# A change to a kernel

A Trainium2 kernel in raw Bass. Each change is traced through the code before it is run; then its result is given, and at the end why.

## The inputs

From the reference program:

~~~python
kernel_name = 'mk_seq_preln_d1_jaxref_r8_6cd500'
~~~

The reference program's inputs, by name, type and shape:

~~~text
L0_attn_x: float32 [4, 512, 256]
L0_attn_Wq: float32 [256, 256]
L0_attn_Wk: float32 [256, 256]
L0_attn_Wv: float32 [256, 256]
L0_attn_Wo: float32 [256, 256]
L0_attn_lq1: float32 [8]
L0_attn_lk1: float32 [8]
L0_attn_lq2: float32 [8]
L0_attn_lk2: float32 [8]
L0_ffn_router_weight: float32 [16, 256]
L0_ffn_e_bias: float32 [16]
L0_ffn_w_up: float32 [16, 256, 128]
L0_ffn_w_down: float32 [16, 128, 256]
L0_ffn_shared_up: float32 [256, 512]
L0_ffn_shared_down: float32 [512, 256]
~~~

## The kernel

This version passes the check below. Parts that the changes do not touch are left out, as marked.

~~~python
import math
from contextlib import ExitStack
from collections import namedtuple
import concourse.bass as bass
from concourse import mybir
F32 = mybir.dt.float32
F32R = mybir.dt.float32r
BF16 = mybir.dt.bfloat16
ALU = mybir.AluOpType
ACT = mybir.ActivationFunctionType
AX = mybir.AxisListType
P = 128
# ... lines 13 to 23 left out
def allocator(nc, stack, where, block=""):
    def tensor(name, shape, dt=F32):
        where[name] = stack.enter_context(nc.sbuf_tensor(block + name, list(shape), dt))
# ... lines 27 to 29 left out
    def sems(names):
        for name in names.split():
            where[name] = stack.enter_context(nc.semaphore(block + name))
    return tensor, banks, sems
def chained(eng, semaphore, base=0):
    count = [0]
    def link(ins):
        count[0] += 1
        ins.then_inc(semaphore, 1)
        eng.wait_ge(semaphore, base + count[0])
    link.count = count
    return link
def stand(eng, passed):
    eng.sem_inc(passed, 1)
# ... lines 44 to 55 left out
        for dst, at, low in ((S.q, 4 * b + m, 2), (S.k, 4 * b + D.KC + m, 1)):
# ... lines 57 to 75 left out
def load_v(sp, K, S, i, j):
    sp.dma_start(K.v_ring[:, j].rearrange("p t h w -> p (t h w)"),
                 S.v[bass.ds(i, 1)].rearrange("g p w -> (g p) w")).then_inc(K.v_loaded[j], 16)
STEP_LOADS = 1 + 4
def project(nc, D, K, S):
    B, T, E, TB, KC, G, HD, VD, VW = D.B, D.T, D.E, D.TB, D.KC, D.G, D.HD, D.VD, D.VW
    made = {}
    with ExitStack() as st:
        tensor, banks, sems = allocator(nc, st, made, "project_")
# ... lines 85 to 103 left out
        x_loaded = [st.enter_context(nc.semaphore(f"x_loaded{n}")) for n in range(TB + B - 1)]
        sems("passed lam_loaded eps_set ident_set ones_set masks_set rings_set w_high w_low table_in dve_step var_ready "
             "std_ready xn_ready xT_turned xTh_ready xTl_ready qk_done v_done ph_ready pl_ready "
             "v_copied lam_dot lam_exped")
        M = named(made)
# ... lines 109 to 132 left out
        def _(act):
# ... lines 134 to 144 left out
            def turned_high(b):
                act.wait_ge(M.xT_turned, b + 2)
                act.wait_ge(M.v_done, b + 1)
                for c in range(KC):
                    act.copy(entry(M.xT_h, KC * (b % 2) + c), M.ps_t[c][:, :]).then_inc(M.xTh_ready, 1)
# ... lines 150 to 165 left out
            for n, v in enumerate((S.lq1, S.lk1, S.lq2, S.lk2)):
                act.dma_start(M.lam_in[:, n, :], v.partition_broadcast(P)).then_inc(M.lam_loaded, 16)
# ... lines 168 to 180 left out
        def _(pool):
# ... lines 182 to 184 left out
            pool.sem_inc(M.xTl_ready, KC)
# ... lines 186 to 192 left out
            def low(n):
                high_half = M.w_h[:, n] if n < 3 else K.wo_h[:, :, :]
                low_half = M.w_l[:, n] if n < 3 else K.wo_l[:, :, :]
                pool.wait_ge(M.w_high, n + 1)
                pool.tensor_tensor(low_half, M.w_raw[:, n], high_half.bitcast(F32),
                                   ALU.subtract).then_inc(M.w_low, 1)
# ... lines 199 to 215 left out
        def _(dve):
            def x_tile(b, t):
                return entry(M.x, b * TB + t)
            def norm(b):
# ... lines 220 to 232 left out
                for t in range(TB):
                    dve.tensor_scalar(M.xn[:, t, :], x_tile(b, t), M.mv[:, t, 0:1],
                                      M.rstd[:, t:t + 1], ALU.subtract, ALU.mult).then_inc(M.xn_ready, 1)
            def turned_low(b):
                for c in range(KC):
                    dve.wait_ge(M.xTh_ready, KC * b + c + 1)
                    at = KC * (b % 2) + c
                    dve.tensor_tensor(entry(M.xT_l, at), M.ps_t[c][:, :], entry(M.xT_h, at).bitcast(F32),
                                      ALU.subtract).then_inc(M.xTl_ready, 1)
            def parts_low(b):
                for c in range(4):
                    dve.wait_ge(M.ph_ready, 4 * b + c + 1)
                    dve.scalar_tensor_tensor(entry(K.part_l, 4 * b + c), M.ps_qk[c][:, :],
                                             D.SCALE if c < KC else 1.0,
                                             entry(K.part_h, 4 * b + c).bitcast(F32), ALU.mult,
                                             ALU.subtract).then_inc(M.pl_ready, 1)
# ... lines 249 to 261 left out
            dve.tensor_reduce(M.lam_sum[:, :], M.lam_pr[:, :, :], AX.X, ALU.add).then_inc(M.lam_dot, 1)
            dve.wait_ge(M.lam_exped, 1)
            link(dve.tensor_tensor(K.neg_lam[:, :], M.lam_exp[:, 1:2], M.lam_exp[:, 0:1], ALU.subtract))
            link(dve.tensor_scalar(K.neg_lam[:, :], K.neg_lam[:, :], -LAMBDA_INIT, None, ALU.add))
        @block.tensor
        def _(pe):
            pe.wait_ge(M.ident_set, 2)
            def turn(b):
                pe.wait_ge(M.xTl_ready, KC * b + KC)
                for t in range(TB):
                    pe.wait_ge(M.xn_ready, TB * b + t + 1)
                    for c in range(KC):
                        ins = pe.transpose(M.ps_t[c][:, t * P:(t + 1) * P],
                                           M.xn[:, t, c * P:(c + 1) * P], K.ident[:, :])
                ins.then_inc(M.xT_turned, 1)
            def queries_keys(b, j):
                pe.wait_ge(M.xTl_ready, KC * b + 2 * KC)
                pe.wait_ge(M.pl_ready, 4 * b + 4)
                for part in range(4):
                    n, m = part // KC, part % KC
                    if m == 0:
                        pe.wait_ge(M.w_low, n + 1)
                    for c in range(KC):
                        ins = matmul3(pe, M.ps_qk[part][:, :],
# ... lines 286 to 288 left out
                    ins.then_inc(M.qk_done, 1)
            def values(b, j):
                pe.wait_ge(M.w_low, 3)
                pe.wait_ge(M.v_copied, 4 * b + 4)
                for t in range(TB):
                    for c in range(KC):
                        ins = matmul3(pe, M.ps_v[t // 2][:, (t % 2) * E:(t % 2 + 1) * E],
# ... lines 296 to 298 left out
                ins.then_inc(M.v_done, 1)
# ... lines 300 to 306 left out
            with pe.Fori(0, B // 2 - 1) as r:
                pair(2 * r)
            pair(B - 2, last=True)
def mix_tensors(D, tensor):
    H = D.G * 2 * D.TB
    tensor("square", [P, H, D.VD])
# ... lines 313 to 315 left out
    tensor("normed", [P, D.TB, D.E])
# ... lines 317 to 320 left out
def heads_T(K, low, c):
    return K.q_ring[:, 0, 2 * low + c, :]
def rows_T(K, b, low, c):
    return K.q_ring[:, bass.ds(1 + b % 2, 1), 2 * low + c, :].rearrange("p o t -> p (o t)")
def square(pool, D, K, M, b):
    heads = entries(K.attn, b * D.G, D.G).rearrange("p g (x d) -> p (g x) d", d=D.VD)
    pool.tensor_tensor(M.square[:, :, :], heads, heads, ALU.mult).then_inc(K.squared, 1)
def head_spread(act, D, K, M, b):
    act.wait_ge(K.mean_ready, b + 1)
    act.activation(M.head_std[:, :], M.mean_sq[:, :], ACT.Sqrt, bias=K.eps_col[:, 0:1],
                   scale=1.0 / D.VD).then_inc(K.head_std_ready, 1)
# ... lines 332 to 335 left out
def spread(act, D, K, M, b):
    act.wait_ge(K.var_ready, b + 1)
    act.activation(M.std[:, :], M.mv[:, :, 1], ACT.Sqrt, bias=K.eps_col[:, 0:1]
                   ).then_inc(K.std_ready, 1)
def rows_high(act, D, K, M, b):
    act.wait_ge(K.rows_turned, b + 2)
    for c in range(D.KC):
        act.copy(rows_T(K, b, 0, c), M.ps_t[c][:, :]).then_inc(K.xTh_ready, 1)
# ... lines 344 to 354 stand in the diff
    for t in range(D.TB):
        dve.tensor_tensor(M.normed[:, t, :].rearrange("p (g h d) -> p g h d", g=D.G, d=D.VD),
                          heads[:, :, t], scale[:, :, t].unsqueeze(3).to_broadcast([P, D.G, 2, D.VD]),
                          ALU.mult).then_inc(K.heads_normed, 1)
def heads_low(dve, D, K, M, b):
    for c in range(D.KC):
        dve.wait_ge(K.aTh_ready, D.KC * b + c + 1)
# ... lines 362 to 373 stand in the diff
        dve.bn_stats(M.stats[:, t, :], entry(K.x_sb, b * D.TB + t)).then_inc(K.dve_step, 1)
    dve.wait_ge(K.dve_step, base + 2 + D.TB)
    stand(dve, M.passed)
    for t in range(D.TB):
        dve.bn_aggr(M.mv[:, t, :], M.stats[:, t, :]).then_inc(
            K.var_ready if t == D.TB - 1 else K.dve_step, 1)
def norm_rows(dve, D, K, M, b):
    dve.wait_ge(K.std_ready, b + 1)
    dve.reciprocal(M.rstd[:, :], M.std[:, :]).then_inc(K.dve_step, 1)
    dve.wait_ge(K.dve_step, D.MIX_STEPS * b + 4 + 2 * D.TB)
    dve.wait_ge(K.heads_turned, b + 1)
    for t in range(D.TB):
        dve.tensor_scalar(M.normed[:, t, :], entry(K.x_sb, b * D.TB + t), M.mv[:, t, 0:1],
                          M.rstd[:, t:t + 1], ALU.subtract, ALU.mult).then_inc(K.rows_normed, 1)
def rows_low(dve, D, K, M, b):
    for c in range(D.KC):
        dve.wait_ge(K.xTh_ready, D.KC * b + c + 1)
        dve.tensor_tensor(rows_T(K, b, 1, c), M.ps_t[c][:, :], rows_T(K, b, 0, c).bitcast(F32),
                          ALU.subtract).then_inc(K.xTl_ready, 1)
def turn_heads(pe, D, K, M, b):
    pe.wait_ge(K.heads_normed, D.TB * b + D.TB)
    pe.wait_ge(K.y_ready, 2 * b + 2)
# ... lines 396 to 399 left out
def turn(pe, D, K, M, semaphore):
    for c in range(D.KC):
        for t in range(D.TB):
            ins = pe.transpose(M.ps_t[c][:, t * P:(t + 1) * P],
                               M.normed[:, t, c * P:(c + 1) * P], K.ident[:, :])
    ins.then_inc(semaphore, 1)
def project_heads(pe, D, K, M, b):
    pe.wait_ge(K.aTl_ready, D.KC * b + D.KC)
    pe.wait_ge(K.comb_copied, b + 1)
    for t in range(D.TB):
        for c in range(D.KC):
            ins = matmul3(pe, M.ps_x[t // 2][:, (t % 2) * D.E:(t % 2 + 1) * D.E],
                          [heads_T(K, low, c)[:, t * P:(t + 1) * P] for low in range(2)],
                          [w[:, c, :] for w in (K.wo_h, K.wo_l)],
                          start=c == 0, stop=c == D.KC - 1)
    ins.then_inc(K.projected, 1)
def attend(nc, D, K, S):
    T, TB, VD, VW, SH, ROWS, HD, STEPS = D.T, D.TB, D.VD, D.VW, D.SH, D.ROWS, D.HD, D.STEPS
    RING, E, KC, NS, NX = D.RING, D.E, D.KC, D.NS, D.NX
    ROUNDS = STEPS // RING
    made = {}
    with ExitStack() as st:
        tensor, banks, sems = allocator(nc, st, made, "attend_")
        tensor("weights", [P, 2, 2 * E])
# ... lines 424 to 428 left out
        tensor("first", [P, TB, 2, VD])
# ... lines 430 to 432 left out
        made["ps_s"] = st.enter_context(nc.psum_tensor("ps_s", [P, 2, 2, 512], F32))
        banks("ps_m", 2)
        made["ps_t"] = made["ps_x"] = made["ps_m"]
# ... lines 436 to 440 left out
        sems("passed pv_zeroed s_filled exp_done max_filled max_read max_step max_halves m_turned "
             "m_copied weights_high weights_low cut_done pv_stage pv_copied out_turned acc_stored recip_step recip_ready parts_ready mixed")
        M = named(made)
# ... lines 444 to 450 left out
        WEIGHT_ROUNDS = NX // RING
# ... lines 452 to 456 left out
        def _(sp):
            def load_weights(n, j):
                sp.wait_ge(M.weights_low, n + 1)
                up, down = M.weights[:, j % 2, 0:E], M.weights[:, j % 2, E:2 * E]
                if isinstance(n, int):
                    sources = S.shared_up[:, n * P:(n + 1) * P], S.shared_down[n * P:(n + 1) * P, :]
                else:
                    e = bass.ds(n - NS, 1)
                    sources = (S.w_up[e].rearrange("o a i -> (o a) i"), S.w_down[e].rearrange("o i e -> (o i) e"))
                sp.dma_start(up.rearrange("p (c i) -> p c i", c=KC), sources[0].rearrange("(c p) i -> p c i", p=P)
                             ).then_inc(weights_loaded[j % 2], 16)
                sp.dma_start(down, sources[1]).then_inc(weights_loaded[j % 2], 16)
            def load_max(i, j):
                sp.wait_ge(M.m_copied, i + 1)
                for s in range(SH):
# ... lines 472 to 477 stand in the diff
                    load_v(sp, K, S, i + RING - 1, (j - 1) % RING)
                if not (last and j == RING - 1):
                    load_max(i + 1, (j + 1) % RING)
                if weights:
                    load_weights(i, j)
                if not last:
                    sp.wait_ge(M.s_filled, CHUNKS * i + CHUNKS)
                    load_kq(sp, D, K, S, i + RING, j)
            for j in range(RING):
                step(j, j)
                if j + 1 < D.B - STORED_EARLY + 1:
                    store_parts(sp, D, K, S, STORED_EARLY + j)
            sp.wait_ge(K.parts_stored, PARTS_STORED * D.B)
            with sp.Fori(1, WEIGHT_ROUNDS) as r:
                for j in range(RING):
                    step(r * RING + j, j)
            with sp.Fori(WEIGHT_ROUNDS, ROUNDS - 1) as r:
                for j in range(RING):
                    step(r * RING + j, j, weights=False)
            for j in range(RING):
# ... lines 498 to 500 left out
                sp.dma_start(K.x_sb[:, j * TB:(j + 1) * TB, :], S.x[j].rearrange("(t p) e -> p t e", p=P)
                             ).then_inc(K.x_loaded, 16)
        @block.gpsimd
        def _(pool):
            pool.sem_inc(M.weights_low, 2)
            pool.sem_inc(K.y_ready, 4)
            pool.sem_inc(K.comb_copied, 1)
            pool.sem_inc(K.rows_turned, 1)
            def split_low(n, j):
                at = entry(K.ffn_h, n), entry(K.ffn_l, n)
                pool.wait_ge(M.weights_high, n + 1)
                pool.tensor_tensor(at[1], M.weights[:, j % 2, :], at[0].bitcast(F32), ALU.subtract
                                   ).then_inc(M.weights_low, 1)
            def cut(view):
                pool.affine_select(out=view, in_=view, pattern=[[0, SH], [1, P]], compare_op=ALU.is_ge,
                                   fill=0.0, base=0, channel_multiplier=-1).then_inc(M.cut_done, 1)
            def mix(i, j):
# ... lines 518 to 520 left out
                for n, o in enumerate((M.first, M.second)):
                    pool.tensor_tensor(o[:, :, :, :], pv[:, :, :, n, 0:VD],
                                       M.recip[:, j % 2, :, :, n].unsqueeze(3).to_broadcast([P, TB, 2, VD]),
                                       ALU.mult).then_inc(M.parts_ready, 1)
                pool.wait_ge(M.parts_ready, 2 * i + 2)
                pool.tensor_tensor(entry(K.attn, i), M.first[:, :, :, :].rearrange("p t h d -> p (t h d)"),
                                   M.second[:, :, :, :].rearrange("p t h d -> p (t h d)"), ALU.add
                                   ).then_inc(M.mixed, 1)
            def step(i, j, first=False, weights=True):
                pool.wait_ge(M.exp_done, CHUNKS * i + 2 + 2)
                stand(pool, M.passed)
                cut(M.probs[:, 0:2].rearrange("p u n q -> p (u n) q")[:, :, 0:P])
                pool.wait_ge(M.exp_done, CHUNKS * i + 4 + 2)
                stand(pool, M.passed)
# ... lines 535 to 538 left out
                stand(pool, M.passed)
                halves = M.probs[:, 4].rearrange("p n (a q) -> p (n a) q", a=2)
                cut(halves[:, :, 0:P])
                if not first:
# ... lines 543 to 545 left out
            for j in range(RING):
                step(j, j, first=j == 0)
            with pool.Fori(1, WEIGHT_ROUNDS) as r:
                for j in range(RING):
                    step(r * RING + j, j)
            with pool.Fori(WEIGHT_ROUNDS, ROUNDS - 1) as r:
# ... lines 552 to 559 left out
        def _(act):
# ... lines 561 to 579 left out
            def step(i, j, first=False, last=False, weights=True):
                exp(i, 0, (CHUNKS * j) % 2)
                if not first:
# ... lines 583 to 592 left out
                if last and j == 1:
                    head_spread(act, D, K, M, 0)
# ... lines 595 to 598 left out
            for j in range(RING):
                step(j, j, first=j == 0)
            with act.Fori(1, WEIGHT_ROUNDS) as r:
# ... lines 602 to 604 left out
            with act.Fori(WEIGHT_ROUNDS, ROUNDS - 1) as r:
# ... lines 606 to 612 left out
        def _(dve):
# ... lines 614 to 616 left out
            def reduce(i, j, f, first=False):
                tile, heads = FILLS[f]
                if f == 0 and not first:
# ... lines 620 to 625 left out
            def halves(i, first=False):
                dve.wait_ge(M.max_read, NF * i + NF + 2)
                if not first:
# ... lines 629 to 631 left out
                dve.tensor_tensor(M.neg_max2[:, :, 1, :], M.neg_max[:, :, :],
                                  M.neg_max2[:, :, 0, :].bitcast(F32), ALU.subtract
                                  ).then_inc(M.max_halves, 1)
            def store(i, j):
# ... lines 636 to 643 left out
                dve.reciprocal(r.rearrange("p t h two -> p t (h two)"), M.sums_pv[:, j % 2, :, :, VD]
                               ).then_inc(M.recip_step, 1)
                dve.wait_ge(M.recip_step, i + 1)
                odd = r.rearrange("p t h two -> p (t h) two")[:, :, 1]
                dve.tensor_scalar(odd, odd, K.neg_lam[:, 0:1], None, ALU.mult).then_inc(M.recip_ready, 1)
# ... lines 649 to 654 stand in the diff
                        reduce(i + 2, (j + 2) % RING, f)
                    if f == 3 and not first:
                        store(i - 1, (j - 1) % RING)
                if ahead:
                    halves(i + 2)
                if last and j == 1:
                    mean_square(dve, D, K, M, 0)
                if last and j == 2:
# ... lines 663 to 668 stand in the diff
                    reduce(i, i, f, first=i == 0)
                halves(i, first=i == 0)
            for j in range(RING):
                step(j, j, first=j == 0)
            with dve.Fori(1, ROUNDS - 1) as r:
# ... lines 674 to 680 left out
        def _(pe):
# ... lines 682 to 684 left out
            def scores(i, j, u):
# ... lines 686 to 689 left out
                for n, s, kb, col in chunk(u):
                    q0 = kb * P
                    ins = pe.matmul(M.ps_s[:, parity, n, col:col + T - q0],
                                    K.k_ring[:, j, q0:q0 + P], K.q_ring[:, j, s, q0:T],
                                    start=True, stop=True)
                ins.then_inc(M.s_filled, 1)
# ... lines 696 to 707 left out
            def turn_max(i):
                pe.wait_ge(M.max_halves, i + 1)
                for t in range(TB):
                    ins = pe.transpose(M.ps_turn[0][0:2 * SH, t * P:(t + 1) * P],
                                       M.neg_max2[:, t].bitcast(F32).rearrange("p h s -> p (h s)"),
                                       K.ident[:, :])
                ins.then_inc(M.m_turned, 1)
            def pv(i, j, stage, tiles=None):
# ... lines 716 to 719 left out
                for kb in tiles or ((0,), (1, 3), (2,))[stage]:
                    for s in range(SH):
                        u = {0: s // 2, 1: 2 + s // 2, 2: 4, 3: 2 + s // 2}[kb]
                        n, _, _, col = [c for c in chunk(u) if c[1] == s and c[2] == kb][0]
                        ins = pe.matmul(M.ps_pv[0][32 * s:32 * s + VW, kb * P:T],
# ... lines 725 to 727 left out
                if kb != 1:
                    ins.then_inc(M.pv_stage, 1)
            def turn_out(i):
                pe.wait_ge(M.pv_copied, i + 2)
                for t in range(TB):
                    ins = pe.transpose(M.ps_turn[0][:, t * P:(t + 1) * P],
                                       M.pv_copy[:, t * P:(t + 1) * P], K.ident[:, :])
                ins.then_inc(M.out_turned, 1)
            def step(i, j, first=False, last=False):
# ... lines 737 to 745 left out
                if not first:
# ... lines 747 to 755 left out
                if not first:
# ... lines 757 to 783 left out
            for j in range(RING):
                step(j, j, first=j == 0)
            with pe.Fori(1, ROUNDS - 1) as r:
# ... lines 787 to 795 left out
            turn_out(STEPS - 1)
def experts(nc, D, K, S):
    B, T, E, TB, KC, G, VD, NE, NX, NS = D.B, D.T, D.E, D.TB, D.KC, D.G, D.VD, D.NE, D.NX, D.NS
    GS = NE // GROUPS
    made = {}
# ... lines 801 to 814 stand in the diff
        tensor("top_val", [P, TB])
        tensor("top_key", [P, TB, NE])
        tensor("first_hot", [P, TB, NE])
        tensor("second_hot", [P, TB, NE])
        tensor("order", [P, NE])
        tensor("comb", [P, TB, NE])
        tensor("relu", [P, 2, T])
        tensor("act", [P, 2, T])
        made["act_h"], made["act_l"] = K.k_ring[:, 0:2, :], K.k_ring[:, 2:4, :]
        tensor("weight", [P, 4, T])
        tensor("outT", [P, KC, T])
        tensor("y", [P, 2, 2, E])
        banks("ps_h", 2)
        banks("ps_o", KC)
# ... lines 829 to 835 stand in the diff
        def later(what, b, n, last):
            if n < NX:
# ... lines 838 to 848 stand in the diff
                sp.wait_ge(M.comb_stored, 16 * b + 32)
                stand(sp, M.passed)
            def load_weight(b, e):
                sp.wait_ge(M.weighted, NE * b + e + 1)
                sp.dma_start(M.weight[:, e % 4, :],
                             S.comb[e:e + 1, bass.ds(b * T, T)].rearrange("o t -> (o t)").partition_broadcast(P)
                             ).then_inc(weight_loaded[e % 4], 16)
            def store_out(b, pair):
                sp.wait_ge(K.y_ready, 2 * b + pair + 1 + 4)
                sp.dma_start(S.out.rearrange("b (t p) e -> p (b t) e", p=P)[:, bass.ds(b * TB + 2 * pair, 2), :],
                             M.y[:, pair]).then_inc(M.y_stored, 16)
            store_comb(0)
            def batch(b, first=False, last=False):
                for e in range(NE):
                    load_weight(b, e)
                    if e == 4 and not first:
                        store_out(b - 1, 0)
                        store_out(b - 1, 1)
                if not last:
                    store_comb(b + 1)
            batch(0, first=True)
            with sp.Fori(1, B - 1) as b:
                batch(b)
            batch(B - 1, last=True)
            store_out(B - 1, 0)
            store_out(B - 1, 1)
            sp.wait_ge(M.y_stored, 16 * 2 * B + 16)
        @block.gpsimd
        def _(pool):
            pool.sem_inc(M.weighted, 4)
# ... lines 879 to 881 left out
            pool.sem_inc(M.relu_done, 2)
            pool.sem_inc(M.out_copied, KC)
            def weigh(b, n):
                e = n - NS
                k = NX * b + n
                pool.wait_ge(M.relu_done, k + 1 + 2)
                pool.wait_ge(weight_loaded[e % 4], 16 * ((NE // 4) * b + e // 4 + 1))
                pool.wait_ge(M.low_done, k + 1)
                pool.tensor_tensor(M.act[:, n % 2, :], M.relu[:, n % 2, :], M.weight[:, e % 4, :],
                                   ALU.mult).then_inc(M.weighted, 1)
            pool.memset(M.rw_h[:, :, :].bitcast(F32), 0.0).then_inc(M.rw_zeroed, 1)
# ... lines 893 to 906 stand in the diff
        def _(act):
            act.sem_inc(M.low_done, 2)
            act.sem_inc(M.down_done, 2)
            act.sem_inc(M.act_done, 2)
            act.sem_inc(M.out_turned, 2)
            def copy_logits(b):
                act.wait_ge(M.logits_done, b + 1)
                act.copy(M.logitsT[:, :], M.ps_x[0][0:NE, :]).then_inc(M.logits_copied, 1)
            def score(b):
                act.wait_ge(M.logits_turned, b + 1)
                act.activation(M.score[:, :, :].rearrange("p t e -> p (t e)"),
                               M.ps_x[1][:, 0:TB * NE], ACT.Sigmoid).then_inc(M.scored, 1)
            def copy_comb(b):
                act.wait_ge(M.comb_turned, b + 2)
                act.wait_ge(M.comb_stored, 16 * b + 16)
                act.copy(M.combT[:, :], M.ps_x[0][0:NE, :]).then_inc(K.comb_copied, 1)
            def relu(b, n):
                k = NX * b + n
                act.wait_ge(M.up_done, k + 1)
                act.wait_ge(M.act_done, k + 1)
                act.activation(M.relu[:, n % 2, :], M.ps_h[n % 2][:, :], ACT.Relu).then_inc(M.relu_done, 1)
            def high(b, n):
                k = NX * b + n
                act.wait_ge(M.act_done, k + 1 + 2)
                act.wait_ge(M.down_done, k + 1)
                act.copy(M.act_h[:, n % 2, :], M.act[:, n % 2, :]).then_inc(M.high_done, 1)
            def copy_out(b):
                act.wait_ge(M.down_done, NX * b + NX + 2)
                act.wait_ge(M.out_turned, 2 * b + 2)
# ... lines 936 to 946 stand in the diff
            def batch(b, first=False, last=False):
                for n in range(NX):
                    later(relu, b, n + 2, last)
# ... lines 950 to 969 stand in the diff
            with act.Fori(1, B - 1) as b:
                batch(b)
            batch(B - 1, last=True)
        @block.vector
        def _(dve):
            STEPS = D.MIX_STEPS
            def over(x, n):
                return x[:, :].unsqueeze(2).to_broadcast([P, TB, n])
            def top(link, vals, n, hot):
# ... lines 979 to 981 left out
                link(dve.tensor_tensor(key, key, M.order[:, 0:n].unsqueeze(1).to_broadcast([P, TB, n]), ALU.mult))
                link(dve.tensor_reduce(M.top_val[:, :], key, AX.X, ALU.max))
                link(dve.tensor_tensor(hot, key, over(M.top_val, n), ALU.is_equal))
            def top_one(link, vals, n, hot):
                top(link, vals, n, hot)
                link(dve.scalar_tensor_tensor(vals, hot, FAR, vals, ALU.mult, ALU.add))
            def top_other(link, vals, n, hot, both):
                top(link, vals, n, hot)
                link(dve.tensor_tensor(both, both, hot, ALU.add))
            def route(b, part):
                done = [0, 6, 12, 19, 25, 31][part]
                link = chained(dve, K.dve_step, STEPS * b + 4 + 2 * TB + done)
                groups = [hot[:, :, 0:GROUPS] for hot in (M.first_hot, M.second_hot)]
                chosen, other = M.first_hot[:, :, :], M.second_hot[:, :, :]
# ... lines 996 to 1002 stand in the diff
                                               s[:, :, d:GS], ALU.add))
                    link(dve.tensor_reduce(M.group_score[:, :, :].rearrange("p t g -> p (t g)"),
                                           M.pair_sums[:, :, :], AX.X, ALU.max))
                    link(dve.tensor_copy(M.group_mask[:, :, :], M.group_score[:, :, :]))
                elif part == 1:
                    top_one(link, M.group_mask[:, :, :], GROUPS, groups[0])
                elif part == 2:
                    top_other(link, M.group_mask[:, :, :], GROUPS, groups[1], groups[0])
                    link(dve.tensor_tensor(
                        M.biased[:, :, :].rearrange("p t (g k) -> p t g k", g=GROUPS),
                        M.biased[:, :, :].rearrange("p t (g k) -> p t g k", g=GROUPS),
                        groups[0].unsqueeze(3).to_broadcast([P, TB, GROUPS, GS]), ALU.mult))
                elif part == 3:
                    top_one(link, M.biased[:, :, :], NE, chosen)
                elif part == 4:
                    top_other(link, M.biased[:, :, :], NE, other, chosen)
                else:
                    link(dve.tensor_tensor(chosen, chosen, M.score[:, :, :], ALU.mult))
                    link(dve.tensor_reduce(M.top_val[:, :], chosen, AX.X, ALU.add))
                    link(dve.tensor_scalar(M.top_val[:, :], M.top_val[:, :], 1e-20, None, ALU.add))
                    link(dve.reciprocal(M.top_val[:, :], M.top_val[:, :]))
# ... lines 1024 to 1046 stand in the diff
                rows = entries(K.x_sb, b * TB + 2 * pair, 2)
                dve.tensor_tensor(M.y[:, pair].rearrange("p t e -> p (t e)"),
# ... lines 1049 to 1087 stand in the diff
            batch(B - 1, last=True)
            add_out(B - 1, 0)
            add_out(B - 1, 1)
        @block.tensor
        def _(pe):
            def logits(b):
                pe.wait_ge(K.xTl_ready, KC * b + KC)
                pe.wait_ge(K.var_ready, b + 1)
                for c in range(KC):
                    ins = matmul3(pe, M.ps_x[0][:, :], [w[:, c, :] for w in (M.rw_h, M.rw_l)],
                                  [rows_T(K, b, low, c) for low in range(2)],
                                  start=c == 0, stop=c == KC - 1)
                ins.then_inc(M.logits_done, 1)
            def turn_logits(b):
                pe.wait_ge(M.logits_copied, b + 1)
                stand(pe, M.passed)
                for t in range(TB):
                    ins = pe.transpose(M.ps_x[1][:, t * NE:(t + 1) * NE],
                                       M.logitsT[:, t * P:(t + 1) * P], K.ident[0:NE, 0:NE])
                ins.then_inc(M.logits_turned, 1)
            def turn_comb(b):
                pe.wait_ge(M.comb_ready, b + 1)
                for t in range(TB):
                    ins = pe.transpose(M.ps_x[0][0:NE, t * P:(t + 1) * P], M.comb[:, t, :], K.ident[:, :])
                ins.then_inc(M.comb_turned, 1)
            def up(b, n):
                pe.wait_ge(M.relu_done, NX * b + n + 1)
                for c in range(KC):
                    ins = matmul3(pe, M.ps_h[n % 2][:, :], [w[:, n, c * P:(c + 1) * P] for w in (K.ffn_h, K.ffn_l)],
                                  [rows_T(K, b, low, c) for low in range(2)],
                                  start=c == 0, stop=c == KC - 1)
                ins.then_inc(M.up_done, 1)
            def down(b, n):
                if n == 0:
                    pe.wait_ge(M.out_copied, KC * b + KC)
                pe.wait_ge(M.low_done, NX * b + n + 1 + 2)
                for c in range(KC):
                    ins = matmul3(pe, M.ps_o[c][:, :],
                                  [w[:, n, E + c * P:E + (c + 1) * P] for w in (K.ffn_h, K.ffn_l)],
                                  [a[:, n % 2, :] for a in (M.act_h, M.act_l)],
                                  start=n == 0, stop=n == NX - 1)
                ins.then_inc(M.down_done, 1)
            def turn_out(b, pair):
                pe.wait_ge(M.out_copied, KC * b + 2 * KC)
                for t in range(2):
                    for c in range(KC):
                        ins = pe.transpose(M.ps_t[pair][:, t * E + c * P:t * E + (c + 1) * P],
                                           M.outT[:, c, (2 * pair + t) * P:(2 * pair + t + 1) * P],
# ... lines 1136 to 1147 stand in the diff
            def batch(b, first=False, last=False):
                for n in range(NX):
# ... lines 1150 to 1169 stand in the diff
            with pe.Fori(1, B - 1) as b:
                batch(b)
            batch(B - 1, last=True)
            turn_out(B - 1, 0)
            turn_out(B - 1, 1)
def layer_kernel(nc, x, wq, wk, wv, wo, lq1, lk1, lq2, lk2, router_w, e_bias, w_up, w_down,
                 shared_up, shared_down, out):
    D, S = Shapes(), Tensors()
    kept = {}
    D.B, D.T, D.E = x.shape
    D.HD = lq1.shape[0]
    D.VD = 2 * D.HD
    D.VW = D.VD + 1
    D.KC = D.E // P
    D.TB = D.T // P
    D.SH = 4
    D.ROWS = D.SH * D.HD
    D.G = D.E // D.ROWS
    D.STEPS = D.B * D.G
    D.NE = router_w.shape[0]
    D.NS = shared_up.shape[1] // P
    D.NX = D.NS + D.NE
    D.SCALE = D.HD ** -0.5
    assert D.KC == 2 and D.TB == 4 and D.ROWS == 32 and w_up.shape[2] == P and D.STEPS % 4 == 0 and D.NS == 4 and D.B == 4
    S.x, S.wq, S.wk, S.wv, S.wo, S.lq1, S.lk1, S.lq2, S.lk2 = x, wq, wk, wv, wo, lq1, lk1, lq2, lk2
    S.router_w, S.e_bias, S.w_up, S.w_down = router_w, e_bias, w_up, w_down
    S.shared_up, S.shared_down, S.out = shared_up, shared_down, out
    D.MIX_STEPS = 4 + 2 * D.TB + 35
    D.RING = 4
    S.q = nc.dram_tensor("q_halves", [D.STEPS, D.SH, D.HD, 3, D.T], F32R, kind="Internal").ap()
    S.k = nc.dram_tensor("k_halves", [D.STEPS, D.SH, D.HD, 3, D.T], F32R, kind="Internal").ap()
    S.v = nc.dram_tensor("values", [D.STEPS, P, D.TB * 2 * D.VW], F32, kind="Internal").ap()
    S.comb = nc.dram_tensor("comb_rows", [D.NE, D.B * D.T], F32, kind="Internal").ap()
    with ExitStack() as ctx:
# ... lines 1204 to 1206 left out
        tensor("wo_h", [P, D.KC, D.E], F32R)
        tensor("wo_l", [P, D.KC, D.E], F32R)
        tensor("ffn_h", [P, D.NX, 2 * D.E], F32R)
        tensor("ffn_l", [P, D.NX, 2 * D.E], F32R)
        tensor("eps_col", [P, 1])
        tensor("neg_lam", [P, 1])
        with ExitStack() as attention:
# ... lines 1214 to 1218 left out
            tensor("mask_b", [P, D.SH, P], BF16)
            tensor("zeros_b", [P, D.T], BF16)
            kept["part_h"], kept["part_l"] = (kept[w][:, 2 * D.KC:, :] for w in ("ffn_h", "ffn_l"))
            tensor("v_stage", [P, D.B, D.G, D.TB, 2, D.VW])
            kept["x_sb"] = kept["v_stage"][:].rearrange("p b g t h w -> p (b g t h w)")[
# ... lines 1224 to 1231 stand in the diff
            K = named(kept)
            project(nc, D, K, S)
            attend(nc, D, K, S)
            experts(nc, D, K, S)
_INS = ['L0_attn_x', 'L0_attn_Wq', 'L0_attn_Wk', 'L0_attn_Wv', 'L0_attn_Wo', 'L0_attn_lq1', 'L0_attn_lk1',
# ... lines 1237 to 1254 left out
~~~

## The check

Each version is built for the chip and then run in the instruction-level simulator with its race detector on. The run must end, and the outputs must be finite and agree with the reference within bounds. A version can fail by a data race, a semaphore race, a deadlock, NaN or inf, wrong values, a read of memory that it has not written, or a refusal by the build. The simulator fills memory that was never written with NaN and refuses most reads of bytes that still belong to an earlier tile.

## Change 1, to the kernel above

~~~diff
--- before.py
+++ after.py
@@ -344,11 +344,12 @@
 def mean_square(dve, D, K, M, b):
     dve.wait_ge(K.squared, b + 1)
     dve.tensor_reduce(M.mean_sq[:, :], M.square[:, :, :], AX.X, ALU.add).then_inc(K.mean_ready, 1)
-def norm_heads(dve, D, K, M, b):
+def head_scale(dve, D, K, M, b):
     link = chained(dve, K.dve_step, D.MIX_STEPS * b)
     dve.wait_ge(K.head_std_ready, b + 1)
     link(dve.reciprocal(M.head_rstd[:, :], M.head_std[:, :]))
     link(dve.tensor_scalar(M.head_rstd[:, :], M.head_rstd[:, :], 1.0 - LAMBDA_INIT, None, ALU.mult))
+def norm_heads(dve, D, K, M, b):
     dve.wait_ge(K.rows_turned, b + 1)
     heads = entries(K.attn, b * D.G, D.G).rearrange("p g (t h d) -> p g t h d", t=D.TB, d=D.VD)
     scale = M.head_rstd[:, :].rearrange("p (g t h) -> p g t h", t=D.TB, h=2)
@@ -362,12 +363,13 @@
         dve.tensor_tensor(heads_T(K, 1, c), M.ps_t[c][:, :], heads_T(K, 0, c).bitcast(F32),
                           ALU.subtract).then_inc(K.aTl_ready, 1)
 def add_rows(dve, D, K, M, b):
-    base = D.MIX_STEPS * b + 2
     dve.wait_ge(K.x_loaded, 16 * b + 16)
     dve.wait_ge(K.projected, b + 1)
     for pair in range(2):
         rows = entries(K.x_sb, b * D.TB + 2 * pair, 2).rearrange("p t e -> p (t e)")
         dve.tensor_tensor(rows, rows, M.ps_x[pair][:, :], ALU.add).then_inc(K.dve_step, 1)
+def row_stats(dve, D, K, M, b):
+    base = D.MIX_STEPS * b + 2
     dve.wait_ge(K.dve_step, base + 2)
     stand(dve, M.passed)
     for t in range(D.TB):
@@ -472,6 +474,8 @@
                     sp.dma_start(K.q_ring[3 * ROWS:3 * ROWS + 2, j, s, :].bitcast(F32),
                                  M.m_rows[s::SH, j % 2, :].bitcast(F32)).then_inc(m_loaded[j], 16)
             load_max(0, 0)
+            sp.dma_start(K.rw_raw[:, :], S.router_w).then_inc(K.router_loaded, 16)
+            sp.dma_start(K.bias[:, :], S.e_bias.partition_broadcast(P)).then_inc(K.router_loaded, 16)
             def step(i, j, last=False, weights=True):
                 if not (last and j > 0):
                     sp.wait_ge(M.pv_stage, 3 * i + 3)
@@ -649,6 +653,7 @@
             def step(i, j, first=False, last=False):
                 ahead = not (last and j >= RING - 2)
                 if last and j == 2:
+                    head_scale(dve, D, K, M, 0)
                     norm_heads(dve, D, K, M, 0)
                 for f in range(NF):
                     if ahead:
@@ -663,6 +668,7 @@
                     heads_low(dve, D, K, M, 0)
                 if last and j == 3:
                     add_rows(dve, D, K, M, 0)
+                    row_stats(dve, D, K, M, 0)
                     norm_rows(dve, D, K, M, 0)
             for i in range(2):
                 for f in range(NF):
@@ -801,14 +807,12 @@
     with ExitStack() as st:
         tensor, banks, sems = allocator(nc, st, made, "experts_")
         mix_tensors(D, tensor)
-        tensor("rw_raw", [NE, E])
         tensor("rw_h", [P, KC, P], F32R)
         tensor("rw_l", [P, KC, P], F32R)
         tensor("logitsT", [NE, T])
         tensor("combT", [NE, T])
         tensor("score", [P, TB, NE])
         tensor("biased", [P, TB, NE])
-        tensor("bias", [P, NE])
         tensor("pair_sums", [P, TB * GROUPS, 6])
         tensor("group_score", [P, TB, GROUPS])
         tensor("group_mask", [P, TB, GROUPS])
@@ -829,7 +833,7 @@
         banks("ps_t", 2)
         banks("ps_x", 2)
         weight_loaded = [st.enter_context(nc.semaphore(f"weight_loaded{j}")) for j in range(4)]
-        sems("passed router_loaded order_set rw_turned rw_high rw_low rw_zeroed "
+        sems("passed order_set rw_turned rw_high rw_low rw_zeroed "
              "logits_done logits_copied logits_turned scored comb_ready comb_turned comb_stored "
              "up_done relu_done weighted act_done high_done low_done down_done out_copied out_turned y_stored")
         M = named(made)
@@ -838,11 +842,26 @@
                 what(b, n)
             elif not last:
                 what(b + 1, n - NX)
+        def activate(eng, b, n):
+            k = NX * b + n
+            if n < NS:
+                eng.wait_ge(M.relu_done, k + 1 + 2)
+                eng.wait_ge(M.low_done, k + 1)
+                left = M.relu[:, n % 2, :]
+            else:
+                eng.wait_ge(M.weighted, NE * b + n - NS + 1 + 4)
+                left = M.act[:, n % 2, :]
+            eng.tensor_tensor(M.act[:, n % 2, :], left, M.relu[:, n % 2, :], ALU.mult
+                              ).then_inc(M.act_done, 1)
+        def low(eng, b, n):
+            k = NX * b + n
+            eng.wait_ge(M.high_done, k + 1 + 2)
+            eng.wait_ge(M.down_done, k + 1)
+            eng.tensor_tensor(M.act_l[:, n % 2, :], M.act[:, n % 2, :], M.act_h[:, n % 2, :].bitcast(F32),
+                              ALU.subtract).then_inc(M.low_done, 1)
         block = st.enter_context(nc.Block())
         @block.sync
         def _(sp):
-            sp.dma_start(M.rw_raw[:, :], S.router_w).then_inc(M.router_loaded, 16)
-            sp.dma_start(M.bias[:, :], S.e_bias.partition_broadcast(P)).then_inc(M.router_loaded, 16)
             def store_comb(b):
                 sp.wait_ge(K.comb_copied, b + 2)
                 sp.dma_start(S.comb[:, bass.ds(b * T, T)], M.combT[:, :]).then_inc(M.comb_stored, 16)
@@ -893,14 +912,26 @@
             pool.memset(M.rw_l[:, :, :].bitcast(F32), 0.0).then_inc(M.rw_zeroed, 1)
             for e in range(NE):
                 pool.memset(M.order[:, e:e + 1], float(NE - e)).then_inc(M.order_set, 1)
-            def batch(b, last=False):
-                for n in range(NX):
-                    if n == 0 and not last:
-                        pool.wait_ge(K.mean_ready, b + 1)
-                        square(pool, D, K, M, b + 1)
-                    if n >= NS:
-                        weigh(b, n)
-            with pool.Fori(0, B - 1) as b:
+            def next_square(b):
+                pool.wait_ge(K.mean_ready, b + 1)
+                square(pool, D, K, M, b + 1)
+            def shared(b):
+                activate(pool, b, 0)
+                for n in range(NS):
+                    if n + 1 < NS:
+                        activate(pool, b, n + 1)
+                    low(pool, b, n)
+                    if n == 1:
+                        next_square(b)
+            def batch(b, first=False, last=False):
+                if first:
+                    shared(b)
+                elif not last:
+                    next_square(b)
+                for n in range(NS, NX):
+                    weigh(b, n)
+            batch(0, first=True)
+            with pool.Fori(1, B - 1) as b:
                 batch(b)
             batch(B - 1, last=True)
         @block.scalar
@@ -936,11 +967,11 @@
                 for c in range(KC):
                     act.copy(M.outT[:, c, :], M.ps_o[c][:, :]).then_inc(M.out_copied, 1)
             relu(0, 0)
-            relu(0, 1)
             act.wait_ge(M.rw_turned, 1)
             act.wait_ge(M.rw_zeroed, 2)
             act.copy(M.rw_h[:, :, 0:NE], M.ps_x[0][:, 0:KC * NE].rearrange("p (c e) -> p c e", c=KC)
                      ).then_inc(M.rw_high, 1)
+            relu(0, 1)
             high(0, 0)
             copy_logits(0)
             score(0)
@@ -950,20 +981,21 @@
                     later(high, b, n + 1, last)
                     if first and n == 2:
                         copy_comb(0)
+                        head_spread(act, D, K, M, 1)
                     if not last:
-                        if n == 0:
+                        if n == 1 and not first:
                             head_spread(act, D, K, M, b + 1)
-                        if n == 3:
+                        if n == 4:
                             heads_high(act, D, K, M, b + 1)
-                        if n == 5:
+                        if n == 8:
                             spread(act, D, K, M, b + 1)
-                        if n == 7:
+                        if n == 10:
                             rows_high(act, D, K, M, b + 1)
-                        if n == 9:
+                        if n == 11:
                             copy_logits(b + 1)
-                        if n == 10:
+                        if n == 12:
                             score(b + 1)
-                        if n == 17:
+                        if n == 19:
                             copy_comb(b + 1)
                 copy_out(b)
             batch(0, first=True)
@@ -996,7 +1028,7 @@
                 if part == 0:
                     dve.wait_ge(M.scored, b + 1)
                     link(dve.tensor_tensor(M.biased[:, :, :], M.score[:, :, :],
-                                           M.bias[:, :].unsqueeze(1).to_broadcast([P, TB, NE]), ALU.add))
+                                           K.bias[:, :].unsqueeze(1).to_broadcast([P, TB, NE]), ALU.add))
                     s = M.biased[:, :, :].rearrange("p t (g k) -> p (t g) k", g=GROUPS)
                     for at, d in ((0, 1), (3, 2), (5, 3)):
                         link(dve.tensor_tensor(M.pair_sums[:, :, at:at + GS - d], s[:, :, 0:GS - d],
@@ -1024,23 +1056,6 @@
                     dve.wait_ge(M.comb_turned, b + 1)
                     dve.tensor_tensor(M.comb[:, :, :], chosen, over(M.top_val, NE), ALU.mult
                                       ).then_inc(M.comb_ready, 1)
-            def activate(b, n):
-                k = NX * b + n
-                if n < NS:
-                    dve.wait_ge(M.relu_done, k + 1 + 2)
-                    dve.wait_ge(M.low_done, k + 1)
-                    left = M.relu[:, n % 2, :]
-                else:
-                    dve.wait_ge(M.weighted, NE * b + n - NS + 1 + 4)
-                    left = M.act[:, n % 2, :]
-                dve.tensor_tensor(M.act[:, n % 2, :], left, M.relu[:, n % 2, :], ALU.mult
-                                  ).then_inc(M.act_done, 1)
-            def low(b, n):
-                k = NX * b + n
-                dve.wait_ge(M.high_done, k + 1 + 2)
-                dve.wait_ge(M.down_done, k + 1)
-                dve.tensor_tensor(M.act_l[:, n % 2, :], M.act[:, n % 2, :], M.act_h[:, n % 2, :].bitcast(F32),
-                                  ALU.subtract).then_inc(M.low_done, 1)
             def add_out(b, pair):
                 dve.wait_ge(M.out_turned, 2 * b + pair + 1 + 2)
                 dve.wait_ge(M.y_stored, 32 * b + 16)
@@ -1049,39 +1064,40 @@
                                   rows.rearrange("p t e -> p (t e)"), M.ps_t[pair][:, :], ALU.add
                                   ).then_inc(K.y_ready, 1)
             dve.sem_inc(M.high_done, 2)
-            activate(0, 0)
-            activate(0, 1)
             dve.wait_ge(M.rw_high, 1)
             dve.tensor_tensor(M.rw_l[:, :, 0:NE], M.ps_x[0][:, 0:KC * NE].rearrange("p (c e) -> p c e", c=KC),
                               M.rw_h[:, :, 0:NE].bitcast(F32), ALU.subtract).then_inc(M.rw_low, 1)
-            low(0, 0)
             dve.wait_ge(M.order_set, NE)
-            dve.wait_ge(M.router_loaded, 32)
+            dve.wait_ge(K.router_loaded, 32)
+            for part in range(6):
+                route(0, part)
             def batch(b, first=False, last=False):
                 for n in range(NX):
-                    later(low, b, n + 1, last)
-                    later(activate, b, n + 2, last)
-                    if n == 1 and not first:
-                        add_out(b - 1, 0)
-                        add_out(b - 1, 1)
-                    if first and n < 2:
-                        for part in range(3 * n, 3 * n + 3):
-                            route(0, part)
+                    if not (first and n + 1 < NS):
+                        later(lambda b, n: low(dve, b, n), b, n + 1, last)
+                    if not (first and n + 2 < NS):
+                        later(lambda b, n: activate(dve, b, n), b, n + 2, last)
+                    if n in (1, 2) and not first:
+                        add_out(b - 1, n - 1)
                     if not last:
                         if n == 0:
                             mean_square(dve, D, K, M, b + 1)
                         if n == 2:
+                            head_scale(dve, D, K, M, b + 1)
+                        if n == 3:
                             norm_heads(dve, D, K, M, b + 1)
-                        if n == 3:
+                        if n == 4:
                             heads_low(dve, D, K, M, b + 1)
-                        if n == 5:
+                        if n == 6:
                             add_rows(dve, D, K, M, b + 1)
-                        if n == 6:
+                        if n == 7:
+                            row_stats(dve, D, K, M, b + 1)
+                        if n == 9:
                             norm_rows(dve, D, K, M, b + 1)
-                        if n == 7:
+                        if n == 10:
                             rows_low(dve, D, K, M, b + 1)
-                        if 11 <= n < 17:
-                            route(b + 1, n - 11)
+                        if 13 <= n < 19:
+                            route(b + 1, n - 13)
             batch(0, first=True)
             with dve.Fori(1, B - 1) as b:
                 batch(b)
@@ -1136,12 +1152,12 @@
                                            K.ident[:, :])
                 ins.then_inc(M.out_turned, 1)
             up(0, 0)
-            up(0, 1)
-            pe.wait_ge(M.router_loaded, 32)
+            pe.wait_ge(K.router_loaded, 32)
             for c in range(KC):
-                ins = pe.transpose(M.ps_x[0][:, c * NE:(c + 1) * NE], M.rw_raw[:, c * P:(c + 1) * P],
+                ins = pe.transpose(M.ps_x[0][:, c * NE:(c + 1) * NE], K.rw_raw[:, c * P:(c + 1) * P],
                                    K.ident[0:NE, 0:NE])
             ins.then_inc(M.rw_turned, 1)
+            up(0, 1)
             pe.wait_ge(M.rw_low, 1)
             logits(0)
             turn_logits(0)
@@ -1150,20 +1166,20 @@
                     later(up, b, n + 2, last)
                     if not first and n < 2:
                         turn_out(b - 1, n)
-                    if first and n == 2:
+                    if first and n == 3:
                         turn_comb(0)
                     if not last:
-                        if n == 3:
+                        if n == 4:
                             turn_heads(pe, D, K, M, b + 1)
-                        if n == 5:
+                        if n == 6:
                             project_heads(pe, D, K, M, b + 1)
-                        if n == 7:
+                        if n == 10:
                             turn_rows(pe, D, K, M, b + 1)
-                        if n == 9:
+                        if n == 11:
                             logits(b + 1)
-                        if n == 10:
+                        if n == 12:
                             turn_logits(b + 1)
-                        if n == 18:
+                        if n == 19:
                             turn_comb(b + 1)
                     down(b, n)
             batch(0, first=True)
@@ -1224,8 +1240,10 @@
                 :, 0:D.B * D.TB * D.E].rearrange("p (n e) -> p n e", e=D.E)
             for name in ("x_loaded squared mean_ready head_std_ready dve_step heads_normed heads_turned "
                          "aTh_ready aTl_ready projected var_ready std_ready rows_normed rows_turned "
-                         "xTh_ready xTl_ready y_ready comb_copied").split():
+                         "xTh_ready xTl_ready y_ready comb_copied router_loaded").split():
                 kept[name] = attention.enter_context(nc.semaphore("mix_" + name))
+            tensor("rw_raw", [D.NE, D.E])
+            tensor("bias", [P, D.NE])
             kept["parts_stored"] = attention.enter_context(nc.semaphore("parts_stored"))
             for name in ("kq_loaded", "v_loaded"):
                 kept[name] = [attention.enter_context(nc.semaphore(f"{name}{j}")) for j in range(D.RING)]
~~~

### Trace

1. The diff, hunk by hunk.
 - `norm_heads` splits into `head_scale` (`head_std`, `head_rstd`, `dve_step`) and `norm_heads`.
 - `add_rows` splits; `row_stats` takes the `bn_stats`/`bn_aggr` part (`dve_step`, `var_ready`).
 - The attend `sp` queue gains loads of `K.rw_raw` and `K.bias` on `K.router_loaded`; the attend tail on DVE calls the split helpers.
 - `rw_raw`, `bias` and `router_loaded` move from `M` to `K`; their loads leave the experts block.
 - `activate` and `low` take an engine. Pool runs both for batch 0, n = 0..3, in `shared`; DVE keeps the rest.
 - Pool's `square` becomes `next_square`; its loop now starts at 1.
 - The ACT, DVE and PE schedules shift; `route(0, ·)` moves to the DVE prologue; `up(0,1)` and `relu(0,1)` move later.

2. Split helpers and `dve_step`. The count per batch is 2 (`head_scale`) + 2 (`add_rows`) + 4 + 3 (`row_stats`; the last aggregate goes to `var_ready`) + 1 (reciprocal) = 12 = `4 + 2 * TB`. Route adds 35, and `MIX_STEPS` = 47. `row_stats` waits 47b+4, which is 2 scales plus 2 adds. `route(0)` starts from 12, which attention's tail has left there; `head_scale(1)` starts from 47, and route(0) now precedes it wholly. The order of counted steps is unchanged. `base` is defined where it is used.

3. Router data. `kept` gets the two tensors before `K = named(kept)`. The attend `sp` queue writes both, and each adds 16. PE and DVE both wait `K.router_loaded, 32` before `K.rw_raw` and `K.bias` are read. The Trainium skill's DMA page warns that an intermediate value proves nothing; 32 is the full total of the two. With pair_sums width 6, `GS` is 4 by the offsets 1, 2, 3. The growth is about E·4 = 1024 bytes plus one short row per partition while attention lives, too small to sum against hidden tensors.

4. Who performs each activation? Pool does `activate` 0,1,2,3 and `low` 0,1,2,3. DVE skips `low` for n+1 < 4 and `activate` for n+2 < 4, only when `first`. Its first are `activate(0,4)` at n=2 and `low(0,4)` at n=3. Nothing is doubled or missing; `activate(1,0)` at n=NX-2 stays on DVE because that n+2 is not below NS.

5. Legality on Pool. `M.relu`, `M.act`, `M.act_h` and `M.act_l` are SBUF; act_h/act_l are views of `K.k_ring`. No PSUM operand reaches Pool. The output type matches what `split_low` already writes there. Names: `low` and `activate` live in `experts`, and the lambdas resolve there; the comprehension variable `low` is local to its comprehension.

6. Can Pool read stale bytes from its own previous instruction? `low(0,n)` reads `M.act`, which `activate(0,n)` wrote. It waits `high_done` n+3, and `high` waited `act_done` n+3. Same partitions too. Slot reuse: `activate(0,2)` waits `low_done` 3, so low 0 has finished with act[0] and high 0 before it; `relu(0,2)` waits `act_done` 3, so activate 0 has read relu[0]. `low(0,2)` waits `down_done` 3 = 2 + down 0, freeing act_l[0].

7. `high_done` now has a Pool waiter while DVE gives the initial 2. Can 3 be met without DVE? high(0,2) waits `down_done` 3, which needs down 0, which needs low 0. Before low 0 only high 0 and high 1 exist, total 2. So 3 needs DVE's 2 plus high 0, and high 1 follows high 0 on ACT.

8. `act_done` and `low_done` now have two incrementing engines beside ACT, which gives the initial 2. Could DVE's fifth activation overtake Pool's fourth? DVE `activate(0,4)` waits `weighted` 5 = 4 + weigh(0,4). Pool issues weigh(0,4) after low 3, which waited high 3, which waited `act_done` 6. Ordered by waits.
 For `low_done`: DVE `low(0,4)` waits `high_done` 7, high(0,4) waits `act_done` 7, which is DVE's activate 4, again behind weigh(0,4). But weigh(0,4) itself waits only `low_done` 5, so low 3 is known complete only through Pool's own order. The skill's GPSIMD page says each core begins N+1 after finishing its share of N, and an instruction completes when all eight cores are done. So weigh(0,4) complete implies low 3 complete on every core. down(0,3)'s wait for 6 is met by low 3, not by low 4.

9. Deadlock in the prologue. PE: up 0, router transposes, up 1, wait `rw_low`. ACT: relu 0, wait `rw_turned` and `rw_zeroed`, copy rw_h, relu 1. Pool's memsets precede `shared`. DVE: `high_done`, wait `rw_high`, rw_l. Then logits(0), copy_logits and turn_logits. high(0,0) stands before copy_logits on ACT and needs activate 0 on Pool: `relu_done` 3, `low_done` 1, both available. score(0) frees DVE's route. Route part 5 waits `comb_turned` 1; its initial increment is on a left-out line, and `copy_comb`'s b+2 is consistent with one.

10. First batch. DVE n=0: mean_square(1) waits `squared` 2. Pool gives it after low 1, which needs high 1 (ACT n=0) and nothing from DVE. ACT n=2: relu 4, high 3, then copy_comb(0), which needs turn_comb at PE n=3. PE needs before it up 5 (`relu_done` 6 = relu 3, ACT n=1) and down 2 (low 2 on Pool, from high 2 at ACT n=1). All exist. copy_comb releases store_comb, the weight loads and weigh(0,4), hence DVE's activate 4 at n=2. head_spread(1) follows copy_comb, then head_scale(1). No cycle.

11. Middle of a batch. norm_heads DVE 3, turn_heads PE 4, heads_high ACT 4, heads_low DVE 4, project_heads PE 6, add_rows DVE 6, row_stats DVE 7, spread ACT 8, norm_rows DVE 9, turn_rows PE 10, rows_high ACT 10, rows_low DVE 10, logits PE 11, copy_logits ACT 11, turn_logits PE 12, score ACT 12, route DVE 13 to 18, turn_comb PE 19, copy_comb ACT 19.
 Does ACT n=10 block DVE n=10? `low(b,11)` needs high 11, which stands before rows_high and needs down through 9; PE issued that at n=9. At PE n=19, turn_comb precedes down 19; DVE's route part at 18 needs low 19, whose high needs down only through 17. It closes.

12. Reuse of banks. `ps_t`: turn_heads(b+1) waits `y_ready` 2b+4; for b=1 that is 6 = 4 + both add_out(0,·), now at n=1 and 2, before DVE reaches norm_heads. turn_out(·,1) and add_out(·,0) use different banks. `ps_x[0]`: project_heads(1) waits `comb_copied` 2, after copy_comb(0); logits waits `var_ready`, after add_rows has read both banks. `M.normed` is guarded by `rows_turned` and `heads_turned`.

13. `next_square`: batches 0, 1, 2 give squares 1, 2, 3, as before. Square(2) waits `mean_ready` 2, so mean_square(1) has read `M.square`. The last batch issues none, and mean_square is skipped there.

14. No fault was found. The riskiest access is DVE's `low(0,4)` raising `low_done` after Pool's low 3; `eng.wait_ge(M.weighted, NE * b + n - NS + 1 + 4)` closes it, with Pool's order. The residual doubt is how strictly the detector takes that shared semaphore, and unseen initial increments. The forecast is a pass.

Verdict before the run: it passes the check (chance of passing: 84 in 100).

### Result

The version passed the check.

## Why change 1 passed

A near version deadlocked:

~~~text
DeadlockException: Deadlock detected!
simulate(): machine quiescent with 34 timeline(s) still parked — deadlock:
  core 0 I-4453: parked on SemWait { wait: SyncWait { sync_type: semaphore, id: 117, ant_name: Some("mix_comb_copied"), wait_mode: sem_ge_imm, wait_value: Some(2), wait_reg: None }, receive_overhead_ns: 0 }
  core 0 I-4758: parked on SemWait { wait: SyncWait { sync_type: semaphore, id: 211, ant_name: Some("experts_high_done"), wait_mode: sem_ge_imm, wait_value: Some(6), wait_reg: None }, receive_overhead_ns: 8 }
[cut]
~~~

From that version to this one:

~~~diff
--- before.py
+++ after.py
@@ -913,4 +913,7 @@
             for e in range(NE):
                 pool.memset(M.order[:, e:e + 1], float(NE - e)).then_inc(M.order_set, 1)
+            def next_square(b):
+                pool.wait_ge(K.mean_ready, b + 1)
+                square(pool, D, K, M, b + 1)
             def shared(b):
                 activate(pool, b, 0)
@@ -919,10 +922,11 @@
                         activate(pool, b, n + 1)
                     low(pool, b, n)
+                    if n == 1:
+                        next_square(b)
             def batch(b, first=False, last=False):
                 if first:
                     shared(b)
-                if not last:
-                    pool.wait_ge(K.mean_ready, b + 1)
-                    square(pool, D, K, M, b + 1)
+                elif not last:
+                    next_square(b)
                 for n in range(NS, NX):
                     weigh(b, n)
@@ -976,8 +980,9 @@
                     later(relu, b, n + 2, last)
                     later(high, b, n + 1, last)
-                    if first and n == 3:
+                    if first and n == 2:
                         copy_comb(0)
+                        head_spread(act, D, K, M, 1)
                     if not last:
-                        if n == 1:
+                        if n == 1 and not first:
                             head_spread(act, D, K, M, b + 1)
                         if n == 4:
~~~

The fragile place is batch 0, where Pool both finishes the shared experts and supplies `square(1)`. In the near version Pool ran all of `shared(0)` first, so `square(1)` stood behind `low(0,3)`, which waits `high_done` 6: DVE's 2 plus high 0 to 3. ACT issues `high(0,3)` at n=2, but its n=1 held `head_spread(1)`, waiting `mean_ready` 2 from `mean_square(1)`, which needs that square. The message shows the wait on `experts_high_done` for 6, which only `low(0,3)` makes. The wait on `mix_comb_copied` for 2 is likely `store_comb(0)`, downstream.

Here `if n == 1:` / `next_square(b)` puts the square behind `low(0,1)`, and `head_spread` follows `high(0,3)` at n=2. By the code either move alone opens this cycle (not run).

Moving `copy_comb(0)` to n=2 prevents a second one (not run alone). At n=3 it stood behind `high(0,4)`, which waits `act_done` 7, so DVE's `activate(0,4)`, `weighted` 5, `weigh(0,4)`, the weight load, `store_comb(0)` and `comb_copied` 2, which `copy_comb(0)` itself gives. The rule comes from the code: a wait on an in-order queue must not need an increment issued behind it.

On a chip. No chip run of this version is shown, and a pass in the simulator leaves that open.

The trace in hindsight. The forecast was right. Step 10 decided it: it traced `square(1)` after low 1, high 3 before `copy_comb(0)`, and `copy_comb(0)` before high 4 is needed. Step 10 has false words: "nothing from DVE". `low(0,1)` waits `high_done` 4, and 2 of those come from `dve.sem_inc(M.high_done, 2)`; ACT's high 1 also stands behind `score(0)`, which needs DVE's `rw_low`. Both lie in DVE's prologue before the wait in `mean_square(1)`, so the conclusion holds. Step 14 ranked `low_done` as riskiest; the near run points to step 10's ordering. Step 9 rested on a left-out line for the initial `comb_turned`. The pass settles, for the simulator, both doubts of step 14.

To carry over. When work moves to another in-order queue for a first batch, follow each wait there through every engine, and check that no increment it needs is issued behind a wait that needs this queue's later work.
